# A change to a kernel

A Trainium2 kernel in Tile. Each change is traced through the code before it is run; then its result is given, and at the end why.

## The kernel

This version passes the check below. Parts that the changes do not touch are left out, as marked.

~~~python
from contextlib import ExitStack
import concourse.bass as bass
import concourse.tile as tile
from concourse import mybir
from concourse.bass import ds
from concourse.masks import make_identity
from concourse._compat import with_exitstack
F32 = mybir.dt.float32
I32 = mybir.dt.int32
AF = mybir.ActivationFunctionType
OP = mybir.AluOpType
AX = mybir.AxisListType
PSUM = bass.MemoryType.PSUM
DRAM = bass.MemoryType.DRAM
P = 128
EPS = 1e-5
OOB = 65536.0
def bcast_rows(ap, n):
    return bass.AP(tensor=ap.tensor, offset=ap.offset, ap=[[0, P], [1, n]])
@with_exitstack
def gnn_moe_kernel(ctx: ExitStack, tc: tile.TileContext, x, src, dst, wlT, b_l, wrT, gamma, beta,
                   wg1, bg1, wg2, bg2, w1, b1, g1T, be1T, w2, b2, g2T, be2T, w3, b3, out):
    nc = tc.nc
    N, D = x.shape
    NE = src.shape[0]
    E, _, H = w1.shape
    GH = wg1.shape[1]
    KD = D // P
    KH = H // P
    NT = -(-N // P)
    NP = NT * P
    BK = 32
    BL = -(-NE // (P * BK))
    NC = BK * BL
    TRASH = NP
    ROWS = TRASH + P
    W = D + 1
    KS = 18
    TG = P // KS
    NG = -(-NT // TG)
    LEN = NC + KS + 1
    assert D == 512 and H == 256 and N < OOB and ROWS < OOB and LEN * P < 1 << 24
    def rows(t):
        return min(P, N - t * P)
    const = ctx.enter_context(tc.tile_pool(name="const", bufs=1))
    dram = ctx.enter_context(tc.tile_pool(name="dram", bufs=1, space=DRAM))
    xn_d = dram.tile([NP, D], F32, name="xn_d")
    agg_d = dram.tile([ROWS, W], F32, name="agg_d")
    d_d = dram.tile([NP, D], F32, name="d_d")
    src_p = dram.tile([LEN, P], I32, name="src_p")
    dst_p = dram.tile([LEN, P], I32, name="dst_p")
    NQ = -(-NT // 7)
    ends = [-(-NT * q // NQ) for q in range(NQ + 1)]
    groups = [list(range(ends[q], ends[q + 1])) for q in range(NQ)]
    GMAX = max(len(g) for g in groups)
    SLOTS = (2 * N + E * (P - 1)) // P
    upto = [min(N, ends[q + 1] * P) for q in range(NQ)]
    done = [max(0, -(-(2 * n - E * (P - 1)) // P)) for n in upto[:-1]] + [SLOTS]
    RW = D + 16
    assert 1 + E <= RW - D
    xs_d = dram.tile([SLOTS + 1, P, RW], F32, name="xs_d")
    z_d = dram.tile([NT // 2, P, D], F32, name="z_d")
    identx = const.tile([P, P + 2], F32, name="identx")
# ... lines 64 to 67 left out
    ones = const.tile([P, P], F32, name="ones")
    nc.vector.memset(ones, 1.0)
    mhalf = const.tile([P, KD], F32, name="mhalf")
    nc.vector.memset(mhalf, -0.5)
    mr = const.tile([P, NT, 2], F32, name="mr")
    nm = const.tile([P, NT], F32, name="nm")
    bn_a = const.tile([P, D], F32, name="bn_a")
    bn_b = const.tile([P, D], F32, name="bn_b")
    w1s = const.tile([P, KD, E, H], F32, name="w1s")
    w2s = const.tile([P, KH, E, H], F32, name="w2s")
    w3s = const.tile([P, KH, E, D], F32, name="w3s")
    b1s = const.tile([P, E, H], F32, name="b1s")
    b2s = const.tile([P, E, H], F32, name="b2s")
    b3s = const.tile([P, E, D], F32, name="b3s")
    gbe = const.tile([P, E, 4, KH], F32, name="gbe")
    wg1s = const.tile([P, KD, GH], F32, name="wg1s")
    bg1s = const.tile([GH, 1], F32, name="bg1s")
    wg2s = const.tile([GH + 1, E], F32, name="wg2s")
    with ExitStack() as gnn:
        big = gnn.enter_context(tc.tile_pool(name="big", bufs=1))
        edge = gnn.enter_context(tc.tile_pool(name="edge", bufs=1))
        first = ExitStack()
        prep = first.enter_context(tc.tile_pool(name="prep", bufs=1))
        work = first.enter_context(tc.tile_pool(name="rows", bufs=2))
        ps = gnn.enter_context(tc.tile_pool(name="ps", bufs=2, space=PSUM))
        fix = gnn.enter_context(tc.tile_pool(name="fix", bufs=1, space=PSUM))
        order = tc.manual_schedule()
        order.__enter__()
        wl = big.tile([P, KD, D], F32, name="wl")
        wr = big.tile([P, KD, D], F32, name="wr")
        gcol = big.tile([P, 3, KD], F32, name="gcol")
        shift = big.tile([P, D], F32, name="shift")
        sumd = big.tile([P, D], F32, name="sumd")
        sumq = big.tile([P, D], F32, name="sumq")
        NU = -(-NT // 2)
        pairs = [list(range(2 * u, min(2 * u + 2, NT))) for u in range(NU)]
        X = {}
        def x_load(u):
            xt = work.tile([P, 2, D], F32, name="xt", bufs=6)
            n = sum(rows(t) for t in pairs[u])
            if n < P * len(pairs[u]):
                nc.vector.memset(xt[:, len(pairs[u]) - 1, :], 0.0)
            lo = pairs[u][0] * P
            if n >= P:
                k = n // P
                nc.sync.dma_start(xt[:, :k, :], x[lo:lo + k * P, :].rearrange("(j p) d -> p j d", p=P))
            if n % P:
                nc.sync.dma_start(xt[:n % P, n // P, :], x[lo + n // P * P:lo + n, :])
            X[u] = xt
        dst_i = prep.tile([P, NC], I32, name="dst_i")
        pad_i = prep.tile([P, 2, LEN - NC + P], I32, name="pad_i")
        full, tail = divmod(NE, NC)
# ... lines 120 to 130 left out
        def copied(j, v, p):
            flat = p[:, :].rearrange("a b -> (a b)")
            n, m = divmod(NE, P)
            nc.sync.dma_start(flat[:n * P].rearrange("(a b) -> a b", b=n), v[:n * P].rearrange("(a b) -> a b", b=n))
            if m:
                nc.sync.dma_start(flat[n * P:NE].rearrange("(o e) -> o e", o=1), v[n * P:].rearrange("(o e) -> o e", o=1))
            n, m = divmod(LEN * P - NE, P)
            nc.sync.dma_start(flat[NE:NE + n * P].rearrange("(p e) -> p e", e=n), pad_i[:, j, :n])
            if m:
                nc.sync.dma_start(flat[NE + n * P:].rearrange("(o e) -> o e", o=1), pad_i[:1, j, :m])
        jrow_i = prep.tile([P, P], I32, name="jrow_i")
        jrow = edge.tile([P, P], F32, name="jrow")
        jrow_p = fix.tile([P, P], F32, name="jrow_p")
        nc.gpsimd.iota(jrow_i, pattern=[[1, P]], base=0, channel_multiplier=0)
        prow_i = prep.tile([P, 1], I32, name="prow_i")
        prow = edge.tile([P, 1], F32, name="prow")
        nc.gpsimd.iota(prow_i, pattern=[[0, 1]], base=0, channel_multiplier=1)
        tile_i = prep.tile([P, TG], I32, name="tile_i")
        nc.gpsimd.iota(tile_i, pattern=[[-KS, TG]], base=0, channel_multiplier=1)
        group_i = prep.tile([P, NG], I32, name="group_i")
        nc.gpsimd.iota(group_i, pattern=[[-TG, NG]], base=0, channel_multiplier=1)
        slot_i = prep.tile([P, TG, KS], I32, name="slot_i")
        nc.gpsimd.iota(slot_i, pattern=[[1, TG], [0, KS]], base=0, channel_multiplier=0)
        NB = NG * TG + 1
# ... lines 155 to 158 left out
        node = prep.tile([P, NB], F32, name="node")
        node_c = prep.tile([P, 1], F32, name="node_c")
        nc.vector.tensor_scalar(node, jrow[:, :NB], float(P), None, op0=OP.mult)
        nc.vector.tensor_scalar(node_c, prow, float(P), None, op0=OP.mult)
        def within(name, i, n, size):
            behind = prep.tile([P, n], F32, name=f"{name}_b")
            of = prep.tile([P, 2, n], F32, name=f"{name}_of")
            nc.vector.tensor_copy(behind, i)
            nc.vector.tensor_scalar(of[:, 0], behind, 0.0, None, op0=OP.is_ge)
            nc.vector.tensor_scalar(of[:, 1], behind, float(size), None, op0=OP.is_lt)
            nc.vector.tensor_mul(of[:, 0], of[:, 0], of[:, 1])
            nc.vector.tensor_mul(of[:, 1], of[:, 0], behind)
            left = prep.tile([P, 1], F32, name=f"{name}_l")
            nc.vector.tensor_reduce(left, of[:, 1], AX.X, OP.add)
            return of, left
        own, in_tile = within("own", tile_i, TG, KS)
        grp, in_group = within("grp", group_i, NG, TG)
        at_q = prep.tile([P, 2], F32, name="at_q")
# ... lines 177 to 179 left out
        nc.vector.tensor_scalar(at_q, at_q, float(P), None, op0=OP.mult)
        off = prep.tile([P, NG], F32, name="off")
        nc.vector.tensor_scalar(off, jrow[:, :NG], float(TG * P), at_q[:, 1:2], op0=OP.mult, op1=OP.add)
        spread = prep.tile([P, P], F32, name="spread")
# ... lines 184 to 186 left out
        desc = prep.tile([P, 4], F32, name="desc")
        nc.vector.memset(desc, 0.0)
        samp = prep.tile([P, BK], F32, name="samp")
        cmp = prep.tile([P, NB, BK], F32, name="cmp")
        low = prep.tile([P, NB], F32, name="low")
        at_b = prep.tile([P, 1], F32, name="at_b")
        at_i = prep.tile([P, 1], I32, name="at_i")
        blk_i = prep.tile([P, BL], I32, name="blk_i")
        blk = prep.tile([P, BL], F32, name="blk")
        cnt = prep.tile([P, 1], F32, name="cnt")
        first_e = prep.tile([P, 1], F32, name="first_e")
        by_grp = prep.tile([P, NG], F32, name="by_grp")
        begin_i = prep.tile([P, NG], I32, name="begin_i")
        bad_i = edge.tile([P, 1], I32, name="bad_i")
        dcol = edge.tile([P, NG, P], F32, name="dcol")
        scol = edge.tile([P, NG, P], I32, name="scol")
        def sampled():
            nc.vector.tensor_copy(samp, dst_i.rearrange("p (b l) -> p b l", l=BL)[:, :, BL - 1])
            nc.vector.tensor_tensor(cmp, samp[:, None, :].to_broadcast([P, NB, BK]),
                                    node[:, :, None].to_broadcast([P, NB, BK]), op=OP.is_lt)
            nc.vector.tensor_reduce(low, cmp, AX.X, OP.add)
        def block_of():
            pb = ps.tile([P, 1], F32, name="pt")
            nc.tensor.matmul(pb[:NB], low, ones[:, 0:1], start=True, stop=True)
            nc.vector.tensor_scalar(at_b[:NB], pb[:NB], float(BL), None, op0=OP.mult)
            nc.vector.tensor_copy(at_i[:NB], at_b[:NB])
            nc.gpsimd.indirect_dma_start(
                out=blk_i[:NB], out_offset=None, in_=dst_p[:, :],
                in_offset=bass.IndirectOffsetOnAxis(ap=at_i[:NB, 0:1], axis=1))
        def first_of():
            nc.vector.tensor_copy(blk[:NB], blk_i[:NB])
            nc.vector.tensor_scalar(blk[:NB], blk[:NB], node_c[:NB], None, op0=OP.is_lt, op1=OP.add,
                                    accum_out=cnt[:NB])
            nc.vector.tensor_add(first_e[:NB], at_b[:NB], cnt[:NB])
            nc.vector.tensor_scalar(by_grp[:NB], grp[:NB, 0], first_e[:NB], None, op0=OP.mult)
            pb = ps.tile([P, NG], F32, name="pt")
            nc.tensor.matmul(pb, spread[:NB], by_grp[:NB], start=True, stop=True)
            nc.vector.tensor_scalar(by_grp, pb, at_q[:, 0:1], None, op0=OP.add)
            nc.vector.tensor_copy(begin_i, by_grp)
        SL = {}
        def slots_load(g):
            SL[g] = [prep.tile([P, P], I32, name=n, bufs=2) for n in ("sl_d", "sl_s")]
            for tl, p in zip(SL[g], (dst_p, src_p)):
                nc.gpsimd.indirect_dma_start(
                    out=tl, out_offset=None, in_=p[:, :],
                    in_offset=bass.IndirectOffsetOnAxis(ap=begin_i[:, g:g + 1], axis=1))
        def slots_turn(g):
            sl_d, sl_s = SL.pop(g)
            sf = prep.tile([P, 2, P], F32, name="sf", bufs=2)
            nc.vector.tensor_copy(sf[:, 0], sl_d)
            nc.vector.tensor_scalar(sf[:, 0], sf[:, 0], off[:, g:g + 1], None, op0=OP.subtract)
            nc.vector.tensor_copy(sf[:, 1], sl_s)
            pc = ps.tile([P, 2, P], F32, name="pt")
            for j in range(2):
                nc.tensor.transpose(pc[:, j], sf[:, j], ident)
            nc.vector.tensor_copy(dcol[:, g], pc[:, 0])
            nc.vector.tensor_copy(scol[:, g], pc[:, 1])
        def checked():
# ... lines 245 to 247 left out
            ends_ = prep.tile([P, 2], F32, name="ends_")
            nc.vector.tensor_copy(ends_[:, 0:1], dst_i[:, NC - 1:])
            nc.vector.tensor_copy(ends_[:, 1:2], dst_i[:, 0:1])
            pb = ps.tile([P, 2], F32, name="pt")
# ... lines 252 to 257 left out
            pu = ps.tile([P, 1], F32, name="pt")
            nc.tensor.matmul(pu, ones, desc[:, 3:4], start=True, stop=True)
            nc.vector.tensor_scalar(bad_i, pu, 0.5, None, op0=OP.is_gt)
        NZ = NT // 2
        XT, Z = {}, {}
        def stats(u):
            for j, t in enumerate(pairs[u]):
                st = work.tile([P, 6], F32, name="st", bufs=4)
                nc.vector.bn_stats(st, X[u][:, j, :])
                nc.vector.bn_aggr(mr[:, t, :], st)
            v = mr[:, pairs[u][0]:pairs[u][-1] + 1, 1]
            nc.vector.tensor_scalar(v, v, EPS, None, op0=OP.add)
            nc.gpsimd.tensor_tensor(v, v, mhalf[:, :len(pairs[u])], op=OP.pow)
        def normed_rows(u):
            lo, hi = pairs[u][0], pairs[u][-1] + 1
            nc.vector.scalar_tensor_tensor(nm[:, lo:hi], mr[:, lo:hi, 0], -1.0, mr[:, lo:hi, 1],
                                           op0=OP.mult, op1=OP.mult)
            for j, t in enumerate(pairs[u]):
                nc.scalar.activation(X[u][:, j, :], X[u][:, j, :], AF.Identity, bias=nm[:, t:t + 1],
                                     scale=mr[:, t, 1:2])
        def rows_store(u):
            lo, n = pairs[u][0] * P, len(pairs[u])
            nc.sync.dma_start(xn_d[lo:lo + n * P, :].rearrange("(j p) d -> p j d", p=P), X[u][:, :n, :])
        def turned(work, rows_):
            pt = ps.tile([P, KD, P], F32, name="pt")
            for k in range(KD):
                nc.tensor.transpose(pt[:, k, :], rows_[:, k * P:(k + 1) * P], ident)
            xT = work.tile([P, KD, P], F32, name="xT")
            nc.scalar.copy(xT, pt)
            return xT
        def product(p, xT, w, start, stop):
            for k in range(KD):
                nc.tensor.matmul(p, xT[:, k, :], w[:, k, :], start=start and k == 0, stop=stop and k == KD - 1)
        def shift_of(xT):
            pz = ps.tile([P, D], F32, name="ph")
            product(pz, xT, wr, True, False)
            product(pz, xT, wl, False, True)
            near = work.tile([P, D], F32, name="near", bufs=1)
            nc.scalar.copy(near, pz)
            pm = ps.tile([P, D], F32, name="pa")
            nc.tensor.matmul(pm, ones, near, start=True, stop=True)
            nc.scalar.mul(shift, pm, 1.0 / P)
        def z_of(u):
            xT = XT.pop(u)
            if u == 0:
                shift_of(xT)
            Z[u] = ps.tile([P, D], F32, name="ph")
            product(Z[u], xT, wr, True, True)
        def z_store(u):
            zt = work.tile([P, D], F32, name="zt")
            nc.vector.tensor_sub(zt, Z.pop(u), shift)
            nc.sync.dma_start(z_d[u], zt)
# ... lines 310 to 342 left out
        second = ExitStack()
        work = second.enter_context(tc.tile_pool(name="chunks", bufs=2))
        def mean_of(cnt):
            rc = work.tile([P, 2], F32, name="rc")
            nc.vector.tensor_scalar(rc[:, 0:1], cnt, 1.0, None, op0=OP.max)
            nc.vector.reciprocal(rc[:, 1:2], rc[:, 0:1])
            return rc[:, 1:2]
        def early(t):
            return t % 2 == 0 and t // 2 < NZ
        def own_load(work, t):
            a = work.tile([P, D], F32, name="xo", bufs=3)
            nc.sync.dma_start(a, z_d[t // 2] if early(t) else xn_d[t * P:(t + 1) * P, :])
            return a
        def summed(work, t, ph, z):
            r = rows(t)
            dt = work.tile([P, D], F32, name="dt")
            if early(t):
                nc.vector.tensor_add(dt, ph, z)
            else:
                nc.vector.tensor_sub(dt, ph, shift)
            sq = work.tile([P, D], F32, name="sq", bufs=1)
            nc.scalar.activation(sq, dt, AF.Square)
            nc.vector.tensor_add(sumd[:r], sumd[:r], dt[:r])
            nc.vector.tensor_add(sumq[:r], sumq[:r], sq[:r])
            nc.sync.dma_start(d_d[t * P:(t + 1) * P, :], dt)
        fill = edge.tile([P, RW], F32, name="fill")
# ... lines 369 to 392 left out
        SEL, OWN, PH, PA, RC = {}, {}, {}, {}, {}
        def selected(t):
            SEL[t] = work.tile([P, KS, P], F32, name="sel")
            nc.vector.tensor_tensor(SEL[t], jrow_p[:, None, :].to_broadcast([P, KS, P]),
                                    dcol[:, t // TG, (t % TG) * KS:(t % TG + 1) * KS, None].to_broadcast([P, KS, P]),
                                    op=OP.is_equal)
        def counted_edges(t):
            ss = work.tile([P, P], F32, name="ss")
            nc.vector.tensor_reduce(ss, SEL[t].rearrange("p k j -> p j k"), AX.X, OP.add)
            return ss
        def h_part(t, i):
            if i == 0:
                ag = work.tile([P, D], F32, name="ag", bufs=1)
                nc.scalar.activation(ag, PA.pop(t), AF.Copy, scale=RC.pop(t))
                PA[t] = turned(work, ag)
            elif i == 1:
                if early(t):
                    PH[t] = ps.tile([P, D], F32, name="ph")
                product(PH[t], PA.pop(t), wl, early(t), True)
                summed(work, t, PH.pop(t), OWN.pop(t))
# ... lines 413 to 415 left out
        for t in range(NT):
# ... lines 417 to 422 left out
            PA[t] = ps.tile([P, D], F32, name="pa")
            for k in range(KS):
                xg = work.tile([P, D], F32, name="xg", bufs=10)
# ... lines 426 to 432 left out
                if k == 4:
                    pc = fix.tile([P, 1], F32, name="pc")
# ... lines 435 to 440 left out
                if t + 1 < NT and not early(t + 1):
                    if k == 10:
                        OWN[t + 1] = turned(work, OWN[t + 1])
                    if k == 13:
                        PH[t + 1] = ps.tile([P, D], F32, name="ph")
# ... lines 446 to 451 left out
        second = ExitStack()
        work = second.enter_context(tc.tile_pool(name="other", bufs=2))
        flag = nc.values_load(bad_i[0:1, 0:1], skip_runtime_bounds_check_because="it is 0 or 1")
        with tc.If(flag > 0):
            zero = work.tile([P, D], F32, name="zero", bufs=1)
# ... lines 457 to 460 left out
            before = work.tile([P, P], F32, name="before", bufs=1)
            trash = work.tile([P, 1], F32, name="trash", bufs=1)
            trash_i = work.tile([P, 1], I32, name="trash_i", bufs=1)
# ... lines 464 to 466 left out
            with tc.For_i(0, NC, 1) as i:
                dc = work.tile([P, 1], F32, name="fdc", bufs=1)
                di = work.tile([P, 1], I32, name="fdi", bufs=1)
                sc = work.tile([P, 1], I32, name="fsc", bufs=1)
# ... lines 471 to 474 left out
                xg = work.tile([P, D], F32, name="xg")
# ... lines 476 to 478 left out
                pd = ps.tile([P, P], F32, name="pt")
                nc.tensor.transpose(pd, dc.to_broadcast([P, P]), ident)
                res = work.tile([P, W], F32, name="res", bufs=1)
                pa = ps.tile([P, D], F32, name="pa")
                m = work.tile([P, P], F32, name="m", bufs=1)
                nc.vector.tensor_scalar(m, pd, dc, None, op0=OP.is_equal, op1=OP.add, accum_out=res[:, D:])
                earlier = work.tile([P, 2], F32, name="earlier", bufs=1)
                mb = work.tile([P, P], F32, name="mb", bufs=1)
# ... lines 487 to 490 left out
                fx = work.tile([P, 3], F32, name="fx", bufs=1)
                fi = work.tile([P, 1], I32, name="fi", bufs=1)
# ... lines 493 to 503 left out
            for t in range(NT):
                at = work.tile([P, W], F32, name="at")
# ... lines 506 to 508 left out
                ph = ps.tile([P, D], F32, name="ph")
# ... lines 510 to 514 left out
        work = gnn.enter_context(tc.tile_pool(name="nodes", bufs=1))
        sums = ps.tile([P, 2, KD], F32, name="pt")
# ... lines 517 to 520 left out
        mom = work.tile([P, 4, KD], F32, name="mom")
# ... lines 522 to 532 left out
        for v, bn in ((ta, bn_a), (tb, bn_b)):
            pr = ps.tile([P, KD, P], F32, name="pa")
# ... lines 535 to 537 left out
    wts = ctx.enter_context(tc.tile_pool(name="wts", bufs=1))
    sb = ctx.enter_context(tc.tile_pool(name="sb", bufs=2))
    ps = ctx.enter_context(tc.tile_pool(name="ps2", bufs=1, space=PSUM))
    def counted(name, pattern, base, mult):
        shape = [P] + [n for _, n in pattern]
        i = wts.tile(shape, I32, name=f"{name}_i")
        nc.gpsimd.iota(i, pattern=pattern, base=base, channel_multiplier=mult)
        f = wts.tile(shape, F32, name=name)
        nc.vector.tensor_copy(f, i)
        return f
    mr2 = wts.tile([P, NT], F32, name="mr2")
# ... lines 549 to 551 left out
    slot = counted("slot", [[1, SLOTS]], 0, 0)
# ... lines 553 to 555 left out
    seg = wts.tile([P, E, GMAX], F32, name="seg")
    nc.vector.memset(seg, 1.0)
    nc.vector.memset(seg[:, :, 0:1], 0.0)
    seg2 = wts.tile([P, 2, E], F32, name="seg2")
    nc.vector.memset(seg2, 1.0)
    nc.vector.memset(seg2[:, 1, 0:1], 0.0)
    isrow = wts.tile([P, 2], F32, name="isrow")
# ... lines 563 to 565 left out
    t2s = []
    for i in range(2):
        g = wts.tile([GH + 1, P], F32, name=f"gts{i}")
        nc.vector.memset(g, 1.0)
        gts.append(g)
        t2 = wts.tile([P, GMAX, RW], F32, name=f"t2{i}")
        nc.vector.memset(t2[:, :, D:], 0.0)
        t2s.append(t2)
    state = wts.tile([P, 2, E], F32, name="state0")
    total = wts.tile([P, 2], F32, name="total0")
    nc.vector.memset(state, 0.0)
    nc.vector.memset(total, 0.0)
    listed = wts.tile([P, 2, SLOTS], F32, name="listed")
    nc.vector.memset(listed[:, 0], float(SLOTS))
    nc.vector.memset(listed[:, 1], 0.0)
    JOBS = {}
    class Step:
        def __init__(self):
            self.mv = sb.tile([P, 2, 3], F32, name="mv", bufs=6)
            self.used = []
        def stats(self, row, a):
            st = sb.tile([P, 6], F32, name=f"st{row}", bufs=3)
            nc.vector.bn_stats(st, a)
            nc.vector.bn_aggr(self.mv[:, row, 0:2], st)
            self.used.append(row)
            return self.mv[:, row, 1:2], self.mv[:, row, 2:3]
        def scales(self):
            if self.used:
                lo, hi = min(self.used), max(self.used) + 1
                assert hi - lo == len(self.used)
                self.part = self.mv[:, lo:hi]
                nc.vector.tensor_scalar(self.part[:, :, 1], self.part[:, :, 1], EPS, None, op0=OP.add)
                nc.gpsimd.tensor_tensor(self.part[:, :, 1], self.part[:, :, 1], mhalf[:, :hi - lo], op=OP.pow)
        def shifts(self):
            if self.used:
                nc.vector.scalar_tensor_tensor(self.part[:, :, 2], self.part[:, :, 0], -1.0,
                                               self.part[:, :, 1], op0=OP.mult, op1=OP.mult)
    def normed(out_, in_, scale_shift):
        nc.scalar.activation(out_, in_, AF.Identity, bias=scale_shift[1], scale=scale_shift[0])
    tokens, PL = {}, {}
    def token_load(q, j):
        t = groups[q][j]
        r = rows(t)
        xt = sb.tile([P, D], F32, name="xt")
        dt = sb.tile([P, D], F32, name="dt")
        if r < P:
            nc.vector.memset(xt, 0.0)
        nc.sync.dma_start(xt[:r], x[t * P:t * P + r, :])
        nc.sync.dma_start(dt, d_d[t * P:(t + 1) * P, :])
        tokens[q, j] = xt, dt
    def token_scale(q, j):
        t = groups[q][j]
        xt, dt = tokens[q, j]
        nc.gpsimd.tensor_mul(dt, dt, bn_a)
        nc.gpsimd.tensor_add(dt, dt, bn_b)
        nc.scalar.activation(xt, xt, AF.Identity, bias=nm[:, t:t + 1], scale=mr2[:, t:t + 1])
    def token_sum(q, j, step):
        t = groups[q][j]
        r = rows(t)
        xt, dt = tokens[q, j]
        x1 = sb.tile([P, D], F32, name="x1")
        nc.vector.scalar_tensor_tensor(x1, dt, 0.0, xt, op0=OP.max, op1=OP.add)
        w = nc.sync.dma_start(out[t * P:t * P + r, :], x1[:r])
        tc.declare_no_dep(w.ins, group="added", reason="rows that no expert has seen yet")
        tokens[q, j] = x1, step.stats(0, x1)
    def token_norm(q, j):
        x1, ss = tokens[q, j]
        normed(t2s[q % 2][:, j, :D], x1, ss)
    def token_turn(q, j):
        pt = ps.tile([P, KD, P], F32, name="pt", bufs=2)
        for k in range(KD):
            nc.tensor.transpose(pt[:, k, :], t2s[q % 2][:, j, k * P:(k + 1) * P], ident)
        tt = sb.tile([P, KD, P], F32, name="tt")
        nc.scalar.copy(tt, pt)
        tokens[q, j] = tt
    def token_gate(q, j):
        tt = tokens.pop((q, j))
        pg = ps.tile([GH, P], F32, name="pg")
        for k in range(KD):
            nc.tensor.matmul(pg, wg1s[:, k, :], tt[:, k, :], start=(k == 0), stop=(k == KD - 1))
        g = gts[j % 2]
        nc.scalar.activation(g[:GH], pg, AF.Gelu, bias=bg1s)
        tokens[q, j] = g
    def token_logits(q, j):
        g = tokens.pop((q, j))
        if j == 0:
            PL[q] = ps.tile([P, GMAX, E], F32, name="pl")
        nc.tensor.matmul(PL[q][:, j, :], g, wg2s, start=True, stop=True)
    def route(q):
        nonlocal state, total
# ... lines 656 to 658 left out
        t2 = t2s[q % 2]
        pl = PL[q]
        def small(name):
            return sb.tile([P, GMAX, E], F32, name=name, bufs=1)[:, :n]
        a, o, m1, m2, m = small("ga"), small("go"), small("gm1"), small("gm2"), small("gm")
        s = sb.tile([P, 4, GMAX], F32, name="gs", bufs=1)
        cw = t2[:, :n, D + 1:D + 1 + E]
        def wide(v):
            return v[:, :n, None].to_broadcast([P, n, E])
        def each(v, k=n):
            return v[:, None, :].to_broadcast([P, k, E])
# ... lines 670 to 690 left out
        pr = ps.tile([P, 2, GMAX, E], F32, name="pl")
        nc.tensor.matmul(pr[:, 0, :n], lower, m, start=True, stop=True)
        nc.tensor.matmul(pr[:, 1, :n], ones, m, start=True, stop=True)
        nc.vector.tensor_add(s[:, 2, :n], s[:, 0, :n], s[:, 1, :n])
        nc.vector.reciprocal(s[:, 3, :n], s[:, 2, :n])
# ... lines 696 to 701 left out
        tot = sb.tile([P, E, GMAX], F32, name="tot", bufs=1)
        inc = sb.tile([P, E, GMAX], F32, name="inc", bufs=1)
        if n < GMAX:
            nc.vector.memset(tot, 0.0)
        nc.vector.tensor_copy(tot[:, :, :n], pr[:, 1, :n].rearrange("p t e -> p e t"))
        nc.vector.tensor_tensor_scan(inc.rearrange("p e t -> p (e t)"), seg.rearrange("p e t -> p (e t)"),
                                     tot.rearrange("p e t -> p (e t)"), 0.0, op0=OP.mult, op1=OP.add)
        r, opened = state[:, 0], state[:, 1]
        f = sb.tile([P, 10, E], F32, name="rf", bufs=1)
        f_i = sb.tile([P, 2, E], I32, name="rf_i", bufs=1)
        rowsum, is_open, b0, b1_, db, ce = f[:, 0], f[:, 1], f[:, 2], f[:, 3], f[:, 4], f[:, 5]
        tiles = f[:, 6:8]
# ... lines 714 to 720 left out
        new_state = wts.tile([P, 2, E], F32, name=f"state{(q + 1) % 2}")
        new_total = wts.tile([P, 2], F32, name=f"total{(q + 1) % 2}")
        nc.vector.scalar_tensor_tensor(new_state[:, 0], tiles[:, 1], -float(P), rowsum, op0=OP.mult, op1=OP.add)
        kinds = sb.tile([P, 2, E], F32, name="kinds", bufs=1)
        incl = sb.tile([P, 2, E], F32, name="incl", bufs=1)
        excl = sb.tile([P, 2, E], F32, name="excl", bufs=1)
# ... lines 727 to 740 left out
        nc.vector.tensor_sub(inc, inc, tot)
        nc.vector.tensor_tensor(inc, inc, r[:, :, None].to_broadcast([P, E, GMAX]), op=OP.add)
        nc.vector.tensor_add(o, pr[:, 0, :n], inc[:, :, :n].rearrange("p e t -> p t e"))
        nc.vector.scalar_tensor_tensor(a, o, float(P) - 0.5, each(db), op0=OP.is_lt, op1=OP.mult)
        nc.vector.tensor_tensor(a, a, each(b1_), op=OP.add)
        nc.vector.scalar_tensor_tensor(o, a, float(P), o, op0=OP.mult, op1=OP.add)
        pos = sb.tile([P, 2, GMAX], I32, name="pos")
        pf = sb.tile([P, 2, GMAX], F32, name="pf", bufs=1)
# ... lines 749 to 751 left out
        if rows(g[-1]) < P:
            nc.vector.tensor_scalar(pf[:, :, n - 1], pf[:, :, n - 1], isrow[:, 1:2], None, op0=OP.add)
        nc.vector.tensor_copy(pos[:, :, :n], pf[:, :, :n])
        for j in range(n):
            for i in range(2):
                st = nc.gpsimd.indirect_dma_start(
                    out=xs_d.rearrange("n p c -> (n p) c"),
                    out_offset=bass.IndirectOffsetOnAxis(ap=pos[:, i, j:j + 1], axis=0),
                    in_=t2[:, j, :], in_offset=None, bounds_check=SLOTS * P - 1, oob_is_err=False)
                tc.declare_no_dep(st.ins, group="rows", reason="every row is written once")
                tc.add_to_no_dep_group("rows", st.ins)
            yield
        lo = done[q - 1] if q else 0
        hi = min(SLOTS, 2 * upto[q] // P) if not last else SLOTS
        k = hi - lo
        KM = max((min(SLOTS, 2 * upto[i] // P) if i < NQ - 1 else SLOTS) - (done[i - 1] if i else 0) for i in range(NQ))
        h1 = sb.tile([P, KM, E], F32, name="h1", bufs=1)[:, :k]
        h2 = sb.tile([P, KM, E], F32, name="h2", bufs=1)[:, :k]
        v = sb.tile([P, 3, KM], F32, name="hv", bufs=1)[:, :, :k]
# ... lines 771 to 792 left out
        jobs = wts.tile([P, 2, m], I32, name=f"jobs{q}")
# ... lines 794 to 801 left out
    XE, EV, XT, HN, HT, OE = {}, {}, {}, {}, {}, {}
    PE_, DVE_, ACT_, SP_ = (mybir.EngineType.PE, mybir.EngineType.DVE, mybir.EngineType.Activation,
                            mybir.EngineType.SP)
    def job_load(p):
        sl, e = JOBS[p]
        at = nc.values_load(sl, engines=[SP_], min_val=0, max_val=SLOTS,
                            skip_runtime_bounds_check_because="a tile's number, or SLOTS")
        xe = sb.tile([P, RW], F32, name="xe", bufs=3)
        nc.sync.dma_start(xe, xs_d[ds(at, 1)].rearrange("o p c -> p (o c)"))
        XE[p] = xe
    def job_turn(p):
        xe = XE.pop(p)
        e = nc.values_load(JOBS[p][1], engines=[PE_, DVE_, ACT_], min_val=0, max_val=E - 1,
                           skip_runtime_bounds_check_because="an expert's number")
        to = sb.tile([P, 1], I32, name="to", bufs=24)
        cw = sb.tile([P, 1], F32, name="cw", bufs=24)
        nc.vector.tensor_copy(to, xe[:, D:D + 1])
        nc.vector.tensor_copy(cw, xe[:, D + 1:D + 1 + E][:, ds(e, 1)])
        EV[p] = e, to, cw
        pt = ps.tile([P, KD, P], F32, name="pt", bufs=2)
        for k in range(KD):
            nc.tensor.transpose(pt[:, k, :], xe[:, k * P:(k + 1) * P], ident)
        XT[p] = sb.tile([P, KD, P], F32, name="xT")
        nc.scalar.copy(XT[p], pt)
    def layer(p, i, step):
        e = EV[p][0]
        lhs, w, b, kk = (XT, w1s, b1s, KD) if i == 0 else (HT, w2s, b2s, KH)
        lhs = lhs.pop(p)
        pm = ps.tile([P, H], F32, name="pm", bufs=2)
        for k in range(kk):
            nc.tensor.matmul(pm, lhs[:, k, :], w[:, k, ds(e, 1), :].rearrange("p o h -> p (o h)"),
                             start=(k == 0), stop=(k == kk - 1))
        hn = sb.tile([P, H], F32, name=f"hn{i}")
        nc.vector.tensor_add(hn, pm, b[:, ds(e, 1), :].rearrange("p o h -> p (o h)"))
        HN[p] = hn, step.stats(1 - i, hn)
    def layer_norm(p):
        hn, ss = HN[p]
        normed(hn, hn, ss)
    def layer_turn(p, i):
        e = EV[p][0]
        hn, _ = HN.pop(p)
        hT = sb.tile([P, KH, P], F32, name=f"hT{i}")
        pt = ps.tile([P, KD, P], F32, name="pt", bufs=2)
        for k in range(KH):
            nc.tensor.transpose(pt[:, k, :], hn[:, k * P:(k + 1) * P], ident)
        for k in range(KH):
            gb = gbe[:, ds(e, 1), :, k].rearrange("p o j -> p (o j)")
            nc.scalar.activation(hT[:, k, :], pt[:, k, :], AF.Gelu,
                                 bias=gb[:, 2 * i + 1:2 * i + 2], scale=gb[:, 2 * i:2 * i + 1])
        HT[p] = hT
    def job_out(p):
        e, to, cw = EV.pop(p)
        hT = HT.pop(p)
        po = ps.tile([P, D], F32, name="po")
        for k in range(KH):
            nc.tensor.matmul(po, hT[:, k, :], w3s[:, k, ds(e, 1), :].rearrange("p o h -> p (o h)"),
                             start=(k == 0), stop=(k == KH - 1))
        oe = sb.tile([P, D], F32, name="oe", bufs=3)
        nc.vector.tensor_add(oe, po, b3s[:, ds(e, 1), :].rearrange("p o h -> p (o h)"))
        nc.scalar.mul(oe, oe, cw)
        st = nc.gpsimd.indirect_dma_start(
            out=out[:, :], out_offset=bass.IndirectOffsetOnAxis(ap=to[:, 0:1], axis=0),
            in_=oe, in_offset=None, bounds_check=N - 1, oob_is_err=False, compute_op=OP.add)
        tc.add_to_no_dep_group("added", st.ins)
    def prepare(q):
        n = len(groups[q])
        step = Step()
        for i in range(n + 5):
            yield
            step.shifts()
            step = Step()
            if i < n:
                token_load(q, i)
            if 0 <= i - 4 < n:
                token_turn(q, i - 4)
            if 0 <= i - 5 < n:
                token_gate(q, i - 5)
                token_logits(q, i - 5)
            if 0 <= i - 3 < n:
                token_norm(q, i - 3)
            if 0 <= i - 1 < n:
                token_scale(q, i - 1)
            if 0 <= i - 2 < n:
                token_sum(q, i - 2, step)
            step.scales()
        yield
        yield from route(q)
    def more(w):
        return next(w, "end") != "end"
    parts = [2 * len(g) + 13 for g in groups]
    w = prepare(0)
    while more(w):
        pass
    q, lo, sent = 1, 0, 0
    w = prepare(1)
    prev = Step()
    loaded = 0
    for s in range(SLOTS + 5):
        step = Step()
        prev.shifts()
        while loaded < s + 3 and loaded in JOBS:
            job_load(loaded)
            loaded += 1
        if 0 <= s - 2 < SLOTS:
            layer_norm(s - 2)
        if 0 <= s - 4 < SLOTS:
            layer_norm(s - 4)
        if 0 <= s - 3 < SLOTS:
            layer(s - 3, 1, step)
        if 0 <= s - 1 < SLOTS:
            layer(s - 1, 0, step)
        step.scales()
        if 0 <= s - 2 < SLOTS:
            layer_turn(s - 2, 0)
        if 0 <= s - 4 < SLOTS:
            layer_turn(s - 4, 1)
        if s < SLOTS:
            job_turn(s)
        if 0 <= s - 5 < SLOTS:
            job_out(s - 5)
        if q < NQ:
            span = max(1, done[q - 1] - lo - 3)
            while w and (sent * span < (s + 1 - lo) * parts[q] or s + 1 == done[q - 1]):
                sent += 1
                if not more(w):
                    w = None
            if s + 1 == done[q - 1]:
                lo = done[q - 1]
                q += 1
                sent = 0
                w = prepare(q) if q < NQ else None
        prev = step
def kernel(**inputs):
    import numpy as np
    import concourse.bacc as bacc
    from concourse.bass_utils import run_bass_kernel_spmd as run
    a = {k: np.asarray(v) for k, v in inputs.items()}
    E, H = a["L0_ffn_g1"].shape
    def columns(v):
        return v.reshape(E * H // P, P).T
    g, f = "L0_gnn_", "L0_ffn_"
    args = {
        "x": a["x"], "src": a["src"], "dst": a["dst"],
        "wlT": a[g + "W_l"].T, "b_l": a[g + "b_l"], "wrT": a[g + "W_r"].T,
        "gamma": a[g + "gamma"], "beta": a[g + "beta"],
        "wg1": a[f + "Wg1"], "bg1": a[f + "bg1"], "wg2": a[f + "Wg2"], "bg2": a[f + "bg2"],
        "w1": a[f + "W1"], "b1": a[f + "b1"].reshape(-1),
        "g1T": columns(a[f + "g1"]), "be1T": columns(a[f + "be1"]),
        "w2": a[f + "W2"], "b2": a[f + "b2"].reshape(-1),
        "g2T": columns(a[f + "g2"]), "be2T": columns(a[f + "be2"]),
        "w3": a[f + "W3"], "b3": a[f + "b3"],
    }
    nc = bacc.Bacc("TRN2", target_bir_lowering=False, num_devices=1)
    arrays, aps = {}, []
    for name, v in args.items():
        v = np.ascontiguousarray(v)
        arrays[f"in_{name}"] = v
        aps.append(nc.dram_tensor(f"in_{name}", v.shape, mybir.dt.from_np(v.dtype), kind="ExternalInput").ap())
    aps.append(nc.dram_tensor("out_0", a["x"].shape, F32, kind="ExternalOutput").ap())
    with tile.TileContext(nc) as tc:
        gnn_moe_kernel(tc, *aps)
    r = run(nc, [arrays], core_ids=[0])
    return r.results[0]["out_0"]
~~~

## The check

Each version is built for the chip and then run in the instruction-level simulator with its race detector on. The run must end, and the outputs must be finite and agree with the reference within bounds. A version can fail by a data race, a semaphore race, a deadlock, NaN or inf, wrong values, a read of memory that it has not written, or a refusal by the build. The simulator fills memory that was never written with NaN and refuses most reads of bytes that still belong to an earlier tile. Tile gives a tile its slot at its first write; tiles of one tag take their slots in the order in which the code first writes them, while other ready work may be reordered; a deadlock over slots is found when the kernel is built.

## Change 1, to the kernel above

~~~diff
--- before.py
+++ after.py
@@ -581,7 +581,7 @@
     JOBS = {}
     class Step:
         def __init__(self):
-            self.mv = sb.tile([P, 2, 3], F32, name="mv", bufs=6)
+            self.mv = sb.tile([P, 3, 3], F32, name="mv", bufs=6)
             self.used = []
         def stats(self, row, a):
             st = sb.tile([P, 6], F32, name=f"st{row}", bufs=3)
@@ -606,23 +606,23 @@
     def token_load(q, j):
         t = groups[q][j]
         r = rows(t)
-        xt = sb.tile([P, D], F32, name="xt")
-        dt = sb.tile([P, D], F32, name="dt")
+        xt = sb.tile([P, D], F32, name="xt", bufs=3)
+        dt = sb.tile([P, D], F32, name="dt", bufs=3)
         if r < P:
             nc.vector.memset(xt, 0.0)
         nc.sync.dma_start(xt[:r], x[t * P:t * P + r, :])
         nc.sync.dma_start(dt, d_d[t * P:(t + 1) * P, :])
         tokens[q, j] = xt, dt
-    def token_scale(q, j):
+    def token_scale(q, j, engine):
         t = groups[q][j]
         xt, dt = tokens[q, j]
-        nc.gpsimd.tensor_mul(dt, dt, bn_a)
-        nc.gpsimd.tensor_add(dt, dt, bn_b)
+        engine.tensor_mul(dt, dt, bn_a)
         nc.scalar.activation(xt, xt, AF.Identity, bias=nm[:, t:t + 1], scale=mr2[:, t:t + 1])
     def token_sum(q, j, step):
         t = groups[q][j]
         r = rows(t)
         xt, dt = tokens[q, j]
+        nc.vector.tensor_add(dt, dt, bn_b)
         x1 = sb.tile([P, D], F32, name="x1")
         nc.vector.scalar_tensor_tensor(x1, dt, 0.0, xt, op0=OP.max, op1=OP.add)
         w = nc.sync.dma_start(out[t * P:t * P + r, :], x1[:r])
@@ -632,7 +632,7 @@
         x1, ss = tokens[q, j]
         normed(t2s[q % 2][:, j, :D], x1, ss)
     def token_turn(q, j):
-        pt = ps.tile([P, KD, P], F32, name="pt", bufs=2)
+        pt = ps.tile([P, KD, P], F32, name="pt", bufs=3)
         for k in range(KD):
             nc.tensor.transpose(pt[:, k, :], t2s[q % 2][:, j, k * P:(k + 1) * P], ident)
         tt = sb.tile([P, KD, P], F32, name="tt")
@@ -651,6 +651,7 @@
         if j == 0:
             PL[q] = ps.tile([P, GMAX, E], F32, name="pl")
         nc.tensor.matmul(PL[q][:, j, :], g, wg2s, start=True, stop=True)
+    ROUTE = {}
     def route(q):
         nonlocal state, total
         g = groups[q]
@@ -689,6 +690,7 @@
             nc.vector.tensor_scalar(m2[:, n - 1, :], m2[:, n - 1, :], isrow[:, 0:1], None, op0=OP.mult)
         nc.vector.tensor_add(m, m1, m2)
         pr = ps.tile([P, 2, GMAX, E], F32, name="pl")
+        ahead = small("gp")
         nc.tensor.matmul(pr[:, 0, :n], lower, m, start=True, stop=True)
         nc.tensor.matmul(pr[:, 1, :n], ones, m, start=True, stop=True)
         nc.vector.tensor_add(s[:, 2, :n], s[:, 0, :n], s[:, 1, :n])
@@ -704,6 +706,7 @@
         if n < GMAX:
             nc.vector.memset(tot, 0.0)
         nc.vector.tensor_copy(tot[:, :, :n], pr[:, 1, :n].rearrange("p t e -> p e t"))
+        nc.vector.tensor_copy(ahead, pr[:, 0, :n])
         nc.vector.tensor_tensor_scan(inc.rearrange("p e t -> p (e t)"), seg.rearrange("p e t -> p (e t)"),
                                      tot.rearrange("p e t -> p (e t)"), 0.0, op0=OP.mult, op1=OP.add)
         r, opened = state[:, 0], state[:, 1]
@@ -740,7 +743,7 @@
         yield
         nc.vector.tensor_sub(inc, inc, tot)
         nc.vector.tensor_tensor(inc, inc, r[:, :, None].to_broadcast([P, E, GMAX]), op=OP.add)
-        nc.vector.tensor_add(o, pr[:, 0, :n], inc[:, :, :n].rearrange("p e t -> p t e"))
+        nc.vector.tensor_add(o, ahead, inc[:, :, :n].rearrange("p e t -> p t e"))
         nc.vector.scalar_tensor_tensor(a, o, float(P) - 0.5, each(db), op0=OP.is_lt, op1=OP.mult)
         nc.vector.tensor_tensor(a, a, each(b1_), op=OP.add)
         nc.vector.scalar_tensor_tensor(o, a, float(P), o, op0=OP.mult, op1=OP.add)
@@ -752,15 +755,8 @@
         if rows(g[-1]) < P:
             nc.vector.tensor_scalar(pf[:, :, n - 1], pf[:, :, n - 1], isrow[:, 1:2], None, op0=OP.add)
         nc.vector.tensor_copy(pos[:, :, :n], pf[:, :, :n])
-        for j in range(n):
-            for i in range(2):
-                st = nc.gpsimd.indirect_dma_start(
-                    out=xs_d.rearrange("n p c -> (n p) c"),
-                    out_offset=bass.IndirectOffsetOnAxis(ap=pos[:, i, j:j + 1], axis=0),
-                    in_=t2[:, j, :], in_offset=None, bounds_check=SLOTS * P - 1, oob_is_err=False)
-                tc.declare_no_dep(st.ins, group="rows", reason="every row is written once")
-                tc.add_to_no_dep_group("rows", st.ins)
-            yield
+        ROUTE[q] = pos
+        yield
         lo = done[q - 1] if q else 0
         hi = min(SLOTS, 2 * upto[q] // P) if not last else SLOTS
         k = hi - lo
@@ -799,6 +795,15 @@
         nc.vector.tensor_mul(tiles[:, 0], tiles[:, 0], tiles[:, 1])
         nc.vector.tensor_add(new_state[:, 1], tiles[:, 0], b0)
         state, total = new_state, new_total
+    def send(q, j):
+        for i in range(2):
+            st = nc.gpsimd.indirect_dma_start(
+                out=xs_d.rearrange("n p c -> (n p) c"),
+                out_offset=bass.IndirectOffsetOnAxis(ap=ROUTE[q][:, i, j:j + 1], axis=0),
+                in_=t2s[q % 2][:, j, :], in_offset=None, bounds_check=SLOTS * P - 1, oob_is_err=False)
+            tc.declare_no_dep(st.ins, group="rows", reason="every row is written once")
+            tc.declare_no_dep(st.ins, group="full", reason="a full tile gets no more rows")
+            tc.add_to_no_dep_group("rows", st.ins)
     XE, EV, XT, HN, HT, OE = {}, {}, {}, {}, {}, {}
     PE_, DVE_, ACT_, SP_ = (mybir.EngineType.PE, mybir.EngineType.DVE, mybir.EngineType.Activation,
                             mybir.EngineType.SP)
@@ -806,19 +811,20 @@
         sl, e = JOBS[p]
         at = nc.values_load(sl, engines=[SP_], min_val=0, max_val=SLOTS,
                             skip_runtime_bounds_check_because="a tile's number, or SLOTS")
-        xe = sb.tile([P, RW], F32, name="xe", bufs=3)
-        nc.sync.dma_start(xe, xs_d[ds(at, 1)].rearrange("o p c -> p (o c)"))
+        xe = sb.tile([P, RW], F32, name="xe", bufs=4)
+        ld = nc.sync.dma_start(xe, xs_d[ds(at, 1)].rearrange("o p c -> p (o c)"))
+        tc.add_to_no_dep_group("full", ld.ins)
         XE[p] = xe
     def job_turn(p):
         xe = XE.pop(p)
         e = nc.values_load(JOBS[p][1], engines=[PE_, DVE_, ACT_], min_val=0, max_val=E - 1,
                            skip_runtime_bounds_check_because="an expert's number")
-        to = sb.tile([P, 1], I32, name="to", bufs=24)
-        cw = sb.tile([P, 1], F32, name="cw", bufs=24)
+        to = sb.tile([P, 1], I32, name="to", bufs=14)
+        cw = sb.tile([P, 1], F32, name="cw", bufs=14)
         nc.vector.tensor_copy(to, xe[:, D:D + 1])
         nc.vector.tensor_copy(cw, xe[:, D + 1:D + 1 + E][:, ds(e, 1)])
         EV[p] = e, to, cw
-        pt = ps.tile([P, KD, P], F32, name="pt", bufs=2)
+        pt = ps.tile([P, KD, P], F32, name="pt", bufs=3)
         for k in range(KD):
             nc.tensor.transpose(pt[:, k, :], xe[:, k * P:(k + 1) * P], ident)
         XT[p] = sb.tile([P, KD, P], F32, name="xT")
@@ -831,9 +837,9 @@
         for k in range(kk):
             nc.tensor.matmul(pm, lhs[:, k, :], w[:, k, ds(e, 1), :].rearrange("p o h -> p (o h)"),
                              start=(k == 0), stop=(k == kk - 1))
-        hn = sb.tile([P, H], F32, name=f"hn{i}")
+        hn = sb.tile([P, H], F32, name=f"hn{i}", bufs=3)
         nc.vector.tensor_add(hn, pm, b[:, ds(e, 1), :].rearrange("p o h -> p (o h)"))
-        HN[p] = hn, step.stats(1 - i, hn)
+        HN[p] = hn, step.stats(1 + i, hn)
     def layer_norm(p):
         hn, ss = HN[p]
         normed(hn, hn, ss)
@@ -841,7 +847,7 @@
         e = EV[p][0]
         hn, _ = HN.pop(p)
         hT = sb.tile([P, KH, P], F32, name=f"hT{i}")
-        pt = ps.tile([P, KD, P], F32, name="pt", bufs=2)
+        pt = ps.tile([P, KD, P], F32, name="pt", bufs=3)
         for k in range(KH):
             nc.tensor.transpose(pt[:, k, :], hn[:, k * P:(k + 1) * P], ident)
         for k in range(KH):
@@ -849,88 +855,150 @@
             nc.scalar.activation(hT[:, k, :], pt[:, k, :], AF.Gelu,
                                  bias=gb[:, 2 * i + 1:2 * i + 2], scale=gb[:, 2 * i:2 * i + 1])
         HT[p] = hT
-    def job_out(p):
-        e, to, cw = EV.pop(p)
+    def job_product(p):
+        e = EV[p][0]
         hT = HT.pop(p)
         po = ps.tile([P, D], F32, name="po")
         for k in range(KH):
             nc.tensor.matmul(po, hT[:, k, :], w3s[:, k, ds(e, 1), :].rearrange("p o h -> p (o h)"),
                              start=(k == 0), stop=(k == KH - 1))
+        OE[p] = po
+    def job_bias(p):
+        e = EV[p][0]
         oe = sb.tile([P, D], F32, name="oe", bufs=3)
-        nc.vector.tensor_add(oe, po, b3s[:, ds(e, 1), :].rearrange("p o h -> p (o h)"))
-        nc.scalar.mul(oe, oe, cw)
+        nc.vector.tensor_add(oe, OE[p], b3s[:, ds(e, 1), :].rearrange("p o h -> p (o h)"))
+        OE[p] = oe
+    def job_weigh(p):
+        nc.scalar.mul(OE[p], OE[p], EV[p][2])
+    def job_out(p):
+        _, to, _ = EV.pop(p)
         st = nc.gpsimd.indirect_dma_start(
             out=out[:, :], out_offset=bass.IndirectOffsetOnAxis(ap=to[:, 0:1], axis=0),
-            in_=oe, in_offset=None, bounds_check=N - 1, oob_is_err=False, compute_op=OP.add)
+            in_=OE.pop(p), in_offset=None, bounds_check=N - 1, oob_is_err=False, compute_op=OP.add)
         tc.add_to_no_dep_group("added", st.ins)
-    def prepare(q):
-        n = len(groups[q])
-        step = Step()
-        for i in range(n + 5):
-            yield
-            step.shifts()
-            step = Step()
-            if i < n:
-                token_load(q, i)
-            if 0 <= i - 4 < n:
-                token_turn(q, i - 4)
-            if 0 <= i - 5 < n:
-                token_gate(q, i - 5)
-                token_logits(q, i - 5)
-            if 0 <= i - 3 < n:
-                token_norm(q, i - 3)
-            if 0 <= i - 1 < n:
-                token_scale(q, i - 1)
-            if 0 <= i - 2 < n:
-                token_sum(q, i - 2, step)
-            step.scales()
-        yield
-        yield from route(q)
+    flat = [(q, j) for q in range(NQ) for j in range(len(groups[q]))]
+    moved = 0
+    def advance(step, engine=nc.gpsimd):
+        nonlocal moved
+        k = moved
+        moved += 1
+        def at(lag):
+            return flat[k - lag] if 0 <= k - lag < len(flat) else None
+        def first():
+            for lag, f in ((0, token_load), (6, token_logits), (4, token_turn)):
+                if at(lag):
+                    f(*at(lag))
+            if at(1):
+                token_scale(*at(1), engine)
+            if at(2):
+                token_sum(*at(2), step)
+        def second():
+            if at(3):
+                token_norm(*at(3))
+        def third():
+            if at(5):
+                token_gate(*at(5))
+        return first, second, third
+    def upto_logits(q):
+        return sum(len(g) for g in groups[:q + 1]) + 6
     def more(w):
         return next(w, "end") != "end"
-    parts = [2 * len(g) + 13 for g in groups]
-    w = prepare(0)
-    while more(w):
-        pass
-    q, lo, sent = 1, 0, 0
-    w = prepare(1)
-    prev = Step()
-    loaded = 0
-    for s in range(SLOTS + 5):
+    MATH = 7
+    def run(s, other, prev, engine=nc.gpsimd):
+        nonlocal loaded
+        def at(lag):
+            return 0 <= s - lag < SLOTS
         step = Step()
+        move = advance(step, engine) if other.get("move") else None
+        if other.get("load", True):
+            while loaded < s + 4 and loaded in JOBS and done_sent(loaded):
+                job_load(loaded)
+                loaded += 1
+        if at(0):
+            job_turn(s)
+        for i, lag in ((0, 3), (1, 6)):
+            if at(lag):
+                layer_turn(s - lag, i)
+        if at(9):
+            job_out(s - 9)
+        if at(8):
+            job_bias(s - 8)
+        if move:
+            move[0]()
         prev.shifts()
-        while loaded < s + 3 and loaded in JOBS:
-            job_load(loaded)
-            loaded += 1
-        if 0 <= s - 2 < SLOTS:
-            layer_norm(s - 2)
-        if 0 <= s - 4 < SLOTS:
-            layer_norm(s - 4)
-        if 0 <= s - 3 < SLOTS:
-            layer(s - 3, 1, step)
-        if 0 <= s - 1 < SLOTS:
+        for lag in (2, 5):
+            if at(lag):
+                layer_norm(s - lag)
+        if move:
+            move[1]()
+        if at(8):
+            job_weigh(s - 8)
+        for f in other.get("do", ()):
+            f()
+        if at(1):
             layer(s - 1, 0, step)
+        if at(4):
+            layer(s - 4, 1, step)
+        if at(7):
+            job_product(s - 7)
+        if move:
+            move[2]()
         step.scales()
-        if 0 <= s - 2 < SLOTS:
-            layer_turn(s - 2, 0)
-        if 0 <= s - 4 < SLOTS:
-            layer_turn(s - 4, 1)
-        if s < SLOTS:
-            job_turn(s)
-        if 0 <= s - 5 < SLOTS:
-            job_out(s - 5)
-        if q < NQ:
-            span = max(1, done[q - 1] - lo - 3)
-            while w and (sent * span < (s + 1 - lo) * parts[q] or s + 1 == done[q - 1]):
-                sent += 1
-                if not more(w):
-                    w = None
-            if s + 1 == done[q - 1]:
-                lo = done[q - 1]
-                q += 1
-                sent = 0
-                w = prepare(q) if q < NQ else None
-        prev = step
+        return step
+    sent = set()
+    def done_sent(p):
+        q = next(i for i in range(NQ) if p < done[i])
+        return q in sent
+    def listed_of(q, w):
+        def f():
+            while more(w):
+                pass
+            sent.add(q)
+        return f
+    with tc.manual_schedule():
+        loaded = 0
+        prev = Step()
+        early_s = -100
+        while moved < upto_logits(0):
+            prev = run(early_s, {"move": True, "load": False}, prev)
+        w = route(0)
+        for i in range(MATH):
+            more(w)
+        for j in range(len(groups[0])):
+            send(0, j)
+            if j == 0:
+                listed_of(0, w)()
+            prev = run(early_s, {"move": True, "load": False}, prev, nc.vector)
+        if NQ > 1:
+            w = route(1)
+            for i in range(MATH):
+                more(w)
+        for q in range(NQ):
+            lo = done[q - 1] if q else 0
+            n = done[q] - lo
+            plan = [dict(do=[]) for _ in range(n)]
+            if q + 1 < NQ:
+                g = len(groups[q + 1])
+                if q:
+                    for i in range(MATH):
+                        if i == 0:
+                            plan[0]["do"].append(lambda q=q: ROUTE.__setitem__("w", route(q + 1)))
+                        plan[min(n - 1, i // 2)]["do"].append(lambda: more(ROUTE["w"]))
+                else:
+                    ROUTE["w"] = w
+                a = 4 if q else 0
+                b = max(a + 1, n - 3)
+                for j in range(g):
+                    plan[a + j * (b - a) // g]["do"].append(lambda q=q, j=j: send(q + 1, j))
+                plan[b - 1]["do"].append(lambda q=q: listed_of(q + 1, ROUTE["w"])())
+                m = upto_logits(q + 2) - upto_logits(q + 1) if q + 2 < NQ else 0
+                a = 3 if q else 0
+                for i in range(m):
+                    plan[a + i * (n - a) // m]["move"] = True
+            for i in range(n):
+                prev = run(lo + i, plan[i], prev)
+        for s in range(SLOTS, SLOTS + 10):
+            prev = run(s, {}, prev)
 def kernel(**inputs):
     import numpy as np
     import concourse.bacc as bacc
~~~

### Trace

1. Hunks in order.
 - `mv` becomes `[P, 3, 3]`, 6 slots.
 - `xt` and `dt` get 3 slots. `token_scale` takes an engine, and the `bn_b` add moves to VectorE in `token_sum`.
 - PSUM `pt` goes from 2 to 3 slots.
 - `route` copies `pr[:, 0]` into the new tile `ahead`, stores `pos` in `ROUTE`, and yields once where it sent rows.
 - `send` is new and adds a no-dependency group "full". `xe` gets 4 slots, `to`/`cw` 14, `hn` 3.
 - `layer` uses row `1 + i`. `job_out` splits into product, bias, weigh and out.
 - `prepare` and the main loop become `advance`, `run` and a plan per group, under `tc.manual_schedule()`.
 - Left out: most of `route`, and the sizes N, NE, E. Parts of `route` are therefore read only through their printed lines.

2. PSUM banks. The tags of `ps2` are `pt` 3, `pg` 1, `pl` 1, `pm` 2 and `po` 1, which is 8. A `pt` tile is 4*128*4 = 2048 bytes, one bank. The Trainium skill gives 8 banks per partition, so the pool fills PSUM exactly. The GNN pools `ps` and `fix` belong to `gnn`, which has closed. It fits for the printed tags.

3. SBUF growth: `xt` +2 KiB, `dt` +2 KiB, `xe` +2112 bytes, `hn0` and `hn1` +1 KiB each, minus the slots saved on `to` and `cw`, plus small `gp`, `mv` and `st2`. That is about 8 KiB. The total needs E and N, so it cannot be formed here.

4. Job pipeline for job p: turn at run p, layer 0 at p+1, norm p+2, `layer_turn(…, 0)` p+3, layer 1 p+4, norm p+5, turn p+6, product p+7, bias and weigh p+8, out p+9. Each dictionary is filled a run before its pop: `HT` at p+3 for p+4 and p+6 for p+7, and `OE` holds PSUM at p+7, SBUF at p+8. `EV.pop` comes last, at p+9. The tail `range(SLOTS, SLOTS + 10)` reaches out for job SLOTS-1 at run SLOTS+8.

5. Slots in run s.
 - `xe`: loads reach s+3 before `job_turn(s)`, so s to s+3 are live, four of four. Job s-1 was read a run earlier.
 - `po`: `job_bias(s - 8)` precedes `job_product(s - 7)`, one bank.
 - `hT0`: turn(s-3) writes while layer(s-4) still reads, two of two; `hT1` and `xT` likewise.
 - `oe` has at most two live of three; `to` needs ten of 14.
 - `xt`: move k loads k after move k-1 summed k-3, so three of three.
 - `x1`: sum of k-2 writes before norm of k-3 reads, two of two. `tt`: turn k-4 before gate k-5, two of two.
 - `gts` across a boundary, j = 6 then 0, both even: logits of j = 6 runs in `move[0]`, before the gate of the next token in `move[2]`.

6. Does `Step.scales` assert? Used rows are 0 (token), 1, 2. Rows 0 and 2 without 1 would break `hi - lo == len(self.used)`. Row 1 is missing only when s-1 is outside 0..SLOTS-1; at s = 0 only row 0 occurs, and after s = SLOTS no run has "move". `mhalf` has 4 columns for at most 3.

7. Statistics order: `layer_norm` at run s uses the previous run's step, and `prev.shifts()` stands before it. `token_sum` in `move[0]` writes the new step, not `prev`. The norm of that token waits for the next move, possibly several runs later. Can its `mv` slot be asked for too early? With n = 14, m = 7, a = 3 the moves fall at 3, 4, 6, 7, 9, 10, 12; the next phase starts at 14+3 = 17. Tiles of runs 12 to 17 are six, and bufs is 6; run 17 reads tile 12 in `move[1]`, before run 18 needs a slot. With n = 12, m = 6 the last move is 10 and the next 15, again six tiles. Tight, but enough.

8. PSUM tag `pl`, one slot, carries `PL[q]`, then `pr`, then `PL[q+1]`. In phase q ≥ 1, `more` number i runs at `i//2`: 0,0,1,1,2,2,3. The first move is at plan 3 and its `token_logits` writes `PL[q+2]` before that run's `do`. So `pr` of route q+1 must be finished after six `more` calls. `nc.vector.tensor_copy(ahead, pr[:, 0, :n])` and the `tot` copy stand before the printed `yield`, and the later add now reads `ahead`. The old `parts` formula is 2n+13: n+6 from `prepare`, n from the sends, one after them, leaving six other yields. The new yield after `ROUTE[q] = pos` would be the seventh, equal to `MATH`. The count is consistent, though the other yields are unseen.

9. The early moves: after `route(0)`, `len(groups[0])` moves run before `route(1)`. If group 0 were longer than group 1, an extra move would do `token_logits(2, 0)` and first-write `PL[2]` while `PL[1]` awaits `route(1)`: a slot deadlock. `ends` uses the ceiling: NT = 79, NQ = 12 gives 0, 7, 14, 20, so 7 and 7 and no excess. NT = 32 gives 7 and 6, which would fail. NT is not printed. Tail handling (`rows(g[-1]) < P`) suits an N that is no multiple of 128, without settling it. This stays a conditional risk.

10. Row buffers: `t2s[q % 2]`. In phase q the norms run three tokens ahead, into group q+3, sharing a tile with group q+1, whose sends happen in the same phase. With n = 14, g = 7: sends at 4 to 10; norm of (q+3, 0) falls at move index 4, run 9, in `move[1]`. Send 0 was issued at 4, send 1 at 5, and the norms at 10 and 12 concern rows 1 and 2. The overwritten row is always already sent in program order, and the tile dependency makes the norm wait. The gate columns are written by a later `route`.

11. `xs_d`: the send declares that it needs no order against "full" loads; the load only joins the group, so it still waits for earlier sends, as the scatter-add to `out` waits for `w`. Could a load touch a row that a later unordered send writes? JOBS from `route` are counted by `done`, before the last group a lower bound on filled tiles, so tiles listed there get no more rows. `done_sent` admits q only after `listed_of`, appended behind all sends at `plan[b - 1]`. For q = 0 it is added after send 0, but "load": False holds loads until all sends are issued.

12. Load availability: listing at n-4, and run n-3 asks for job lo+n, so jobs arrive in time. Phase 0 with n = 7: b = 4, listing at 3. `OE`, `ahead`, `ROUTE` and `sent` all have writers before their reads. `dt` is scaled by `engine.tensor_mul` at lag 1 and shifted by VectorE at lag 2, all in SBUF; GpSimd touches no PSUM.

13. Weighing. The printed lines show no certain fault. The riskiest is the single `pl` slot, closed by the `ahead` copy before `yield` in steady phases, and in the prologue by equal first groups, which depends on the unseen NT. The six `mv` slots are exactly enough. Forecast: it passes, with the slot deadlock as the main alternative and a space refusal next.

Verdict before the run: it passes the check (chance of passing: 69 in 100).

### Result

The version passed the check. It also gave the right result on a Trainium2 chip.

## Why change 1 passed

A near version deadlocked:

~~~text
DeadlockException: Deadlock detected!
Tile pl_10707 (needed by I-10709, InstMatmult from kernel.py::694) is waiting for a slot of tag 'pl' (without tag= or offset=, a tile's tag is its name) of pool 'ps2' (bufs=1); all of that tag's slots are held by pl_10591.
If the tiles on a line above must be live at the same time, raise bufs= for their tag or give some of them another tag.
  line 1029, in kernel: with tile.TileContext(nc) as tc:
~~~

From that version to this one:

~~~diff
--- before.py
+++ after.py
@@ -993,5 +993,5 @@
                 plan[b - 1]["do"].append(lambda q=q: listed_of(q + 1, ROUTE["w"])())
                 m = upto_logits(q + 2) - upto_logits(q + 1) if q + 2 < NQ else 0
-                a = 2 if n > 2 * m else 0
+                a = 3 if q else 0
                 for i in range(m):
                     plan[a + i * (n - a) // m]["move"] = True
~~~

The tightest place is tag `pl`: one slot of `ps2` serves both `PL[q]` and `pr`. The first move of phase q calls `token_logits`, which first-writes `PL[q + 2]`. Its only readers are in the later `route(q + 2)`, so if it takes the slot before `pr` of `route(q + 1)`, that `pr` can never start.

In `run`, `move[0]()` comes before the `do` list. `min(n - 1, i // 2)` puts the seven `more` calls at runs 0, 0, 1, 1, 2, 2, 3. With `a = 3 if q else 0`, six calls precede the first move. The copies of `pr` into `tot` and `ahead` stand before a printed `yield`, and the later add reads `ahead`, so `pr` is free by then. Phase 0 may start at 0 because `route(1)` has already had its `MATH` calls.

The near version began at 2 or 0. Starting at 2 leaves only four calls first, and starting at 0 leaves none. Its message has the `pr` matmul waiting while `pl_10591` holds the slot; the message names only its tag, but it must be `PL[q + 2]`: the same `route` code passes once the moves start later, so `PL[q + 1]` and earlier `pr` tiles do release the slot. Which start applied is not shown.

The earlier kernel ran each `prepare`, including `route`, to its end before the next, which kept the order. The deciding rule, one slot handed over in first-write order, is stated under the check, and the code and the message fit it.

The trace in hindsight. Step 8 decided it: it counted the `more` calls, set the first move at plan 3 against them, and found `pr` finished by then. The near run confirms that danger. A phrase of step 4 is wrong, without harm: not every dictionary is filled one run before its pop, since `HN` is filled at p+1 and popped at p+3.

Step 8's count of six other yields rests on the old `parts` formula, since `route` is partly left out. Step 9's prologue deadlock, conditional on a longer first group than second, does not occur in the passing run at its sizes; other sizes were not run. Step 3 could form no SBUF total; the build settles that the pools fit. Step 11's unordered loads relied on `done` being a lower bound before the last group, with the left-out part of `route` unseen; the chip run gave the right result.

To carry over. When a change interleaves two generators that share a one-slot PSUM tag, count the generator calls issued before the other side's first write to that tag, including the order inside one run. A tile whose readers come later must not take the slot ahead of a tile those readers wait behind.
